# A change to a kernel

A Trainium2 kernel in raw Bass for eight cores. Each change is traced through the code before it is run; then its result is given, and at the end why.

## The kernel

This version passes the check below. Parts that the changes do not touch are left out, as marked.

~~~python
import math
import numpy as np
import ml_dtypes
import concourse.bass as bass
import concourse.mybir as mybir
from concourse.bass_utils import run_bass_kernel_spmd
F32 = mybir.dt.float32
BF16 = mybir.dt.bfloat16
I32 = mybir.dt.int32
AF = mybir.ActivationFunctionType
ALU = mybir.AluOpType
AX = mybir.AxisListType
S = 2048
DM = 2048
H = 16
NOPE = 128
RD = 64
VD = 128
QL = 768
KVL = 512
HID = 5632
NQ = 1024
HG = 4
NGRP = 4
SLOT_K = (8, 16)
SCALE = float(1.0 / math.sqrt(192.0))
LN_EPS = 1e-5
RMS_EPS = 1e-6
MAGIC = 8388608.0
WP = S + NQ
C_HI = 6.28125
C_MID = float(np.float32(2 * np.pi - C_HI))
C_LO = float(np.float64(2 * np.pi) - np.float64(C_HI) - np.float64(np.float32(C_MID)))
INV2PI = float(1.0 / (2 * np.pi))
LOG1E4_32 = float(np.log(10000.0) / 32.0)
class Count:
    def __init__(self, nc, name, table):
        self.guard = nc.semaphore(name)
        self.h = self.guard.__enter__()
        self.name, self.table, self.n = name, table, 0
    def up(self, *key, by=1):
        self.n += by
        self.table[(self.name,) + key] = self.n
        return self.h, by
    def dma(self, *key):
        return self.up(*key, by=16)
    def at(self, *key):
        return self.h, self.table.get((self.name,) + key, 1)
    def now(self):
        return self.h, self.n
class Alloc:
    def __init__(self, nc):
        self.nc = nc
        self.guards = {}
        self.order = {}
        self.k = 0
    def put(self, name, g):
        t = g.__enter__()
        self.guards[name] = g
        self.order[name] = self.k
        self.k += 1
        return t
    def sb(self, name, shape, dt, side=None):
        return self.put(name, self.nc.sbuf_tensor("%s__%d" % (name, self.k), shape, dt, side=side))
    def ps(self, name, shape):
        return self.put(name, self.nc.psum_tensor("%s__%d" % (name, self.k), shape, F32))
    def free(self, *names):
        for name in sorted(names, key=lambda n: -self.order[n]):
            self.guards.pop(name).__exit__(None, None, None)
            self.order.pop(name)
class Mem:
    pass
def dram(nc):
    d = Mem()
    def inp(name, shape, dt=F32):
        return nc.dram_tensor(name, shape, dt, kind="ExternalInput").ap()
    d.x_full = inp("x_full", [S, DM])
    d.x_q = inp("x_q", [NQ, DM])
# ... lines 79 to 88 left out
    d.w_o = inp("w_o", [H * VD, DM])
    d.wq_gate = inp("wq_gate", [HID, DM], I32)
    d.s_gate_t = inp("s_gate_t", [128, 44])
    d.wq_up = inp("wq_up", [HID, DM], I32)
    d.s_up_t = inp("s_up_t", [128, 44])
    d.wq_down = inp("wq_down", [DM, HID], I32)
    d.s_down_r = inp("s_down_r", [1, DM])
    d.y_out = nc.dram_tensor("y", [NQ, DM], F32, kind="ExternalOutput").ap()
    d.g_scr = nc.dram_tensor("g_scr", [HID, DM], BF16, kind="Internal").ap()
    d.u_scr = nc.dram_tensor("u_scr", [HID, DM], BF16, kind="Internal").ap()
    d.d_scr = nc.dram_tensor("d_scr", [DM, HID], BF16, kind="Internal").ap()
    d.x1_scr = nc.dram_tensor("x1_scr", [NQ, DM], F32, kind="Internal").ap()
    return d
def memory(nc):
    al, m = Alloc(nc), Mem()
    m.al = al
    sb, ps = al.sb, al.ps
    m.ones_col = sb("ones_col", [128, 1], BF16)
    m.ones_cf = sb("ones_cf", [128, 1], F32)
    m.epsln = sb("epsln", [128, 1], F32)
    m.epsrms = sb("epsrms", [128, 1], F32)
    m.ones_mat = sb("ones_mat", [128, 128], BF16)
    m.ones_rf = sb("ones_rf", [1, 128], F32)
    m.ones_rb = sb("ones_rb", [1, 512], BF16)
    m.sgate_c = sb("sgate_c", [128, 44], F32)
    m.sup_c = sb("sup_c", [128, 44], F32)
    m.gq_c = sb("gq_c", [128, 6], F32)
    m.gkv_c = sb("gkv_c", [128, 4], F32)
    m.gmeta_sb = sb("gmeta_sb", [1, 2], F32)
    m.gcol = sb("gcol", [128, 2], F32)
# ... lines 119 to 182 left out
    m.ctx = sb("ctx", [128, 16, NQ], BF16, side="right")
# ... lines 184 to 204 left out
    m.wo_sb = sb("wo_sb", [128, 16, DM], BF16, side="right")
    m.h2T = sb("h2T", [128, 16, NQ], BF16)
    m.xqst = sb("xqst", [128, 2, DM], F32, side="right")
    m.x1st = sb("x1st", [128, 2, DM], F32, side="right")
    m.h2st = sb("h2st", [128, 2, DM], BF16, side="right")
    m.sqstf = sb("sqstf", [128, DM], F32, side="right")
    m.st1f = sb("st1f", [128, 8], F32, side="right")
    m.ps_f = [ps("ps_f%d" % i, [128, 512]) for i in range(4)]
    al.free("ps_f3", "ps_f2", "ps_f1", "ps_f0")
    al.free("st1f", "sqstf", "h2st", "x1st", "xqst")
    al.free("wo_sb")
    al.free("ctx")
    m.sdbc = sb("sdbc", [128, DM], F32)
    m.nact = sb("nact", [1, NQ], BF16)
    m.x1r = sb("x1r", [128, 2, 512], F32)
    m.y1 = sb("y1", [128, 2, 512], F32)
    m.sdrow = sb("sdrow", [1, DM], F32)
    m.act_sb = sb("act_sb", [128, 44, NQ], BF16, side="right")
    m.slab = [sb("slab0", [128, 16, 512], BF16, side="right"),
              sb("slab1", [128, 16, 512], BF16, side="right")]
    m.gate_sb = sb("gate_sb", [128, 8, 512], BF16, side="right")
    m.dslab = [sb("dslab0", [128, 4, 512], BF16, side="right"),
               sb("dslab1", [128, 4, 512], BF16, side="right")]
    m.ps_g = [ps("ps_g0", [128, 512]), ps("ps_g1", [128, 512])]
    m.ps_u = [ps("ps_u0", [128, 512]), ps("ps_u1", [128, 512])]
    m.ps_as = ps("ps_as", [1, 1024])
    m.ps_sd = ps("ps_sd", [128, 512])
    al.free("ps_sd", "ps_as", "ps_u1", "ps_u0", "ps_g1", "ps_g0")
    m.ps_d = [ps("ps_d%d" % i, [128, 512]) for i in range(8)]
    return m
class Signals:
    def __init__(self, nc, table):
        def c(name):
            return Count(nc, name, table)
        self.pe, self.dve, self.act, self.pool = c("pe_done"), c("dve_done"), c("act_done"), c("pool_done")
        self.small = c("small_in")
        self.x_in = [c("x_in0"), c("x_in1")]
        self.turned = [c("turned0"), c("turned1")]
        self.weight_in = c("weight_in")
        self.weight0_in = c("weight0_in")
        self.cast_out = c("cast_out")
        self.moved = c("moved")
        self.x1_out = [c("x1_out0"), c("x1_out1")]
        self.slab_in = [c("slab_in0"), c("slab_in1")]
        self.dslab_in = [c("dslab_in0"), c("dslab_in1")]
        self.x1_in = [c("x1_in0"), c("x1_in1")]
        self.y_out = [c("y_out0"), c("y_out1")]
    def leave(self):
        every = [self.pe, self.dve, self.act, self.pool, self.small, *self.x_in, *self.turned, self.weight_in,
                 self.weight0_in, self.cast_out, self.moved, *self.x1_out, *self.slab_in, *self.dslab_in,
                 *self.x1_in, *self.y_out]
        for c in reversed(every):
            c.guard.__exit__(None, None, None)
def is_masked(sl, kc):
    return sl == 0 or kc >= 8
def sync_program(e, d, m, s):
# ... lines 261 to 266 left out
        src = d.x_full[w * 512:(w + 1) * 512, :] if w < 4 else d.x_q[(w - 4) * 512:(w - 3) * 512, :]
# ... lines 268 to 287 left out
    e.wait_ge(*s.pe.at("attention", NGRP - 1))
    e.wait_ge(*s.dve.at("ctx", NGRP - 1))
    e.wait_ge(*s.act.at("exp all", NGRP - 1))
    for tt in range(8):
        b = tt % 2
        if tt >= 2:
            e.wait_ge(*s.dve.at("x1", tt - 2, 3))
        e.dma_start(out=m.xqst[:, b:b + 1, :], in_=d.x_q[tt * 128:(tt + 1) * 128, :]).then_inc(*s.x_in[b].dma("ln2", tt))
        e.wait_ge(*s.dve.at("x1", tt, 3))
        e.dma_start(out=d.x1_scr[tt * 128:(tt + 1) * 128, :], in_=m.x1st[:, b:b + 1, :]).then_inc(*s.x1_out[b].dma(tt))
        e.wait_ge(*s.act.at("ln2 h", tt))
        e.dma_start(out=m.h2T[:, :, tt * 128:(tt + 1) * 128], in_=m.h2st[:, b:b + 1, :],
                    transpose=True).then_inc(*s.turned[b].dma("ln2", tt))
    e.dma_start(out=m.sdrow[:, :], in_=d.s_down_r).then_inc(*s.small.dma("s_down"))
    e.wait_ge(*s.dve.at("s_down"))
    for b in range(2):
        e.wait_ge(*s.x1_out[b].at(6 + b))
        e.wait_ge(*s.turned[b].at("ln2", 6 + b))
    e.wait_ge(*s.cast_out.at(NGRP - 1))
    for sec in range(11):
        for which in range(2):
            src = d.g_scr if which == 0 else d.u_scr
            if sec:
                e.wait_ge(*s.pe.at("gate up", sec - 1, which))
            e.dma_start(out=m.slab[which][:, :, :], in_=src[sec * 512:(sec + 1) * 512, :],
                        transpose=True).then_inc(*s.slab_in[which].dma(sec))
    for ds in range(4):
        for sec in range(11):
            i = ds * 11 + sec
            b = sec % 2
            if ds or sec >= 2:
                p = (ds, sec - 2) if sec >= 2 else (ds - 1, 10 if b == 0 else 9)
                e.wait_ge(*s.pe.at("down", *p))
            e.dma_start(out=m.dslab[b][:, :, :], in_=d.d_scr[ds * 512:(ds + 1) * 512, sec * 512:(sec + 1) * 512],
                        transpose=True).then_inc(*s.dslab_in[b].dma(i))
        for tt in range(8):
            b = tt % 2
            if ds or tt >= 2:
                p = (ds, tt - 2) if tt >= 2 else (ds - 1, 6 + b)
                e.wait_ge(*s.dve.at("y", *p))
            e.dma_start(out=m.x1r[:, b:b + 1, :],
                        in_=d.x1_scr[tt * 128:(tt + 1) * 128, ds * 512:(ds + 1) * 512]).then_inc(*s.x1_in[b].dma(ds, tt))
            e.wait_ge(*s.dve.at("y", ds, tt))
            e.dma_start(out=d.y_out[tt * 128:(tt + 1) * 128, ds * 512:(ds + 1) * 512],
                        in_=m.y1[:, b:b + 1, :]).then_inc(*s.y_out[b].dma(ds, tt))
    for b in range(2):
        e.wait_ge(*s.y_out[b].at(3, 6 + b))
def gpsimd_program(e, d, m, s):
    e.iota(m.iota_pq[:, :], [[-1, 512]], base=0, channel_multiplier=1,
           allow_small_or_imprecise_dtypes=True).then_inc(*s.pool.up("iota rows"))
    e.iota(m.invfr[:, :], [[0, 1]], base=0, channel_multiplier=1,
# ... lines 339 to 350 left out
    for g in range(NGRP):
# ... lines 352 to 361 left out
        e.wait_ge(*s.pe.at("norms", g))
        pieces = []
        for j in range(4):
            pieces.append((d.g_scr[j * 1408:(j + 1) * 1408, :], d.wq_gate[j * 1408:(j + 1) * 1408, :]))
            pieces.append((d.u_scr[j * 1408:(j + 1) * 1408, :], d.wq_up[j * 1408:(j + 1) * 1408, :]))
            pieces.append((d.d_scr[j * 512:(j + 1) * 512, :], d.wq_down[j * 512:(j + 1) * 512, :]))
        for dst, src in pieces[3 * g:3 * g + 3]:
            e.dma_start(out=dst, in_=src).then_inc(*s.cast_out.dma(g))
    e.wait_ge(*s.pe.at("attention", NGRP - 1))
    e.wait_ge(*s.dve.at("ctx", NGRP - 1))
    e.wait_ge(*s.act.at("exp all", NGRP - 1))
    e.dma_start(out=m.wo_sb[:, 0:8, :], in_=d.w_o[0:1024, :].rearrange("(c p) f -> p c f", p=128)).then_inc(*s.weight_in.dma("o 0"))
    e.dma_start(out=m.wo_sb[:, 8:16, :], in_=d.w_o[1024:2048, :].rearrange("(c p) f -> p c f", p=128)).then_inc(*s.weight_in.dma("o 1"))
def tensor_program(t, d, m, s):
# ... lines 376 to 385 left out
        ps = m.ps_c if w < 4 else m.ps_c2
# ... lines 387 to 511 left out
    t.wait_ge(*s.dve.at("ctx", NGRP - 1))
    t.wait_ge(*s.weight_in.at("o 1"))
    for tt in range(8):
        for ds in range(4):
            if tt:
                t.wait_ge(*s.dve.at("x1", tt - 1, ds))
            for c in range(16):
                i = t.matmul(m.ps_f[ds][:, :], m.ctx[:, c:c + 1, tt * 128:(tt + 1) * 128],
                             m.wo_sb[:, c:c + 1, ds * 512:(ds + 1) * 512], start=(c == 0), stop=(c == 15))
            i.then_inc(*pe.up("o", tt, ds))
    t.wait_ge(*s.small.at("s_down"))
    t.wait_ge(*s.dve.at("ln2 shift", 7))
    for j in range(4):
        if j:
            t.wait_ge(*s.dve.at("s_down piece", j - 1))
        t.matmul(m.ps_sd[:, :], m.ones_rf[0:1, 0:128], m.sdrow[0:1, j * 512:(j + 1) * 512],
                 start=True, stop=True).then_inc(*pe.up("s_down", j))
    for b in range(2):
        t.wait_ge(*s.turned[b].at("ln2", 6 + b))
    for sec in range(11):
        for which in range(2):
            t.wait_ge(*s.slab_in[which].at(sec))
            for hcl in range(4):
                hc = sec * 4 + hcl
                for nt in range(2):
                    pp = (m.ps_g if which == 0 else m.ps_u)[nt]
                    if hc:
                        t.wait_ge(*(s.act.at("silu", hc - 1, nt) if which == 0 else s.dve.at("act", hc - 1, nt)))
                    for c in range(16):
                        i = t.matmul(pp[:, :], m.slab[which][:, c:c + 1, hcl * 128:(hcl + 1) * 128],
                                     m.h2T[:, c:c + 1, nt * 512:(nt + 1) * 512], start=(c == 0), stop=(c == 15))
                    last = hcl == 3 and nt == 1
                    i.then_inc(*(pe.up("gate up", sec, which) if last else pe.up("gate" if which == 0 else "up", hc, nt)))
                    if which == 1:
                        t.wait_ge(*s.dve.at("act", hc, nt))
                        i = t.matmul(m.ps_as[0:1, nt * 512:(nt + 1) * 512], m.ones_col[:, 0:1],
                                     m.act_sb[:, hc:hc + 1, nt * 512:(nt + 1) * 512], start=(hc == 0), stop=(hc == 43))
                        if hc == 43:
                            i.then_inc(*pe.up("act sums", nt))
    t.wait_ge(*s.act.at("act sums"))
    for ds in range(4):
        for sec in range(11):
            t.wait_ge(*s.dslab_in[sec % 2].at(ds * 11 + sec))
            for j in range(4):
                hc = sec * 4 + j
                for tt in range(8):
                    if hc == 0 and ds:
                        t.wait_ge(*s.dve.at("y", ds - 1, tt))
                    i = t.matmul(m.ps_d[tt][:, :], m.act_sb[:, hc:hc + 1, tt * 128:(tt + 1) * 128],
                                 m.dslab[sec % 2][:, j:j + 1, :], start=(hc == 0), stop=False)
            i.then_inc(*pe.up("down", ds, sec))
        for tt in range(8):
            t.matmul(m.ps_d[tt][:, :], m.nact[0:1, tt * 128:(tt + 1) * 128], m.ones_rb[0:1, :],
                     start=False, stop=True).then_inc(*pe.up("down sum", ds, tt))
def score_index(g, sl, hl, kc):
    return (g * HG * sum(SLOT_K)) + sl * HG * SLOT_K[0] + hl * SLOT_K[sl] + kc
def vector_program(v, d, m, s):
    dve = s.dve
    def after():
        if dve.n:
            v.wait_ge(*dve.now())
    for tile, value in ((m.ones_col, 1.0), (m.ones_cf, 1.0), (m.epsln, LN_EPS), (m.epsrms, RMS_EPS), (m.kmaxn, 0.0),
                        (m.ones_mat, 1.0), (m.ones_rb, 1.0), (m.ones_rf, 1.0)):
# ... lines 575 to 577 left out
    for i in range(2):
# ... lines 579 to 593 left out
    for part in (C_HI, C_MID, C_LO):
        after()
        v.tensor_scalar(m.rt_t1[:, :], m.rt_k[:, :], part, None, ALU.mult).then_inc(*dve.up("part"))
# ... lines 597 to 772 left out
    for tt in range(8):
        b = tt % 2
        for ds in range(4):
            v.wait_ge(*s.pe.at("o", tt, ds))
            v.wait_ge(*s.x_in[b].at("ln2", tt))
            if tt >= 2:
                v.wait_ge(*s.x1_out[b].at(tt - 2))
                v.wait_ge(*s.act.at("ln2 h", tt - 2))
            after()
            v.tensor_add(m.x1st[:, b:b + 1, ds * 512:(ds + 1) * 512], m.ps_f[ds][:, :],
                         m.xqst[:, b:b + 1, ds * 512:(ds + 1) * 512]).then_inc(*dve.up("x1", tt, ds))
        if tt:
            v.wait_ge(*s.act.at("ln2 h", tt - 1))
        ln_stats(m.st1f, m.x1st[:, b:b + 1, :], "ln2", tt)
    for j in range(4):
        v.wait_ge(*s.pe.at("s_down", j))
        after()
        v.tensor_copy(m.sdbc[:, j * 512:(j + 1) * 512],
                      m.ps_sd[:, :]).then_inc(*(dve.up("s_down") if j == 3 else dve.up("s_down piece", j)))
    for b in range(2):
        v.wait_ge(*s.turned[b].at("ln2", 6 + b))
        v.wait_ge(*s.x1_out[b].at(6 + b))
    for hc in range(44):
        for nt in range(2):
            sec, last = hc // 4, hc % 4 == 3 and nt == 1
            v.wait_ge(*(s.pe.at("gate up", sec, 1) if last else s.pe.at("up", hc, nt)))
            v.wait_ge(*s.act.at("silu", hc, nt))
            gi = (hc % 4) * 2 + nt
            after()
            v.scalar_tensor_tensor(m.act_sb[:, hc:hc + 1, nt * 512:(nt + 1) * 512], m.ps_u[nt][:, :], m.sup_c[:, hc:hc + 1],
                                   m.gate_sb[:, gi:gi + 1, :], ALU.mult, ALU.mult).then_inc(*dve.up("act", hc, nt))
    for ds in range(4):
        for tt in range(8):
            b = tt % 2
            v.wait_ge(*s.pe.at("down sum", ds, tt))
            v.wait_ge(*s.x1_in[b].at(ds, tt))
            if ds or tt >= 2:
                p = (ds, tt - 2) if tt >= 2 else (ds - 1, 6 + b)
                v.wait_ge(*s.y_out[b].at(*p))
            after()
            v.tensor_mul(m.y1[:, b:b + 1, :], m.ps_d[tt][:, :], m.sdbc[:, ds * 512:(ds + 1) * 512]).then_inc(*dve.up("scaled", ds, tt))
            after()
            v.tensor_add(m.y1[:, b:b + 1, :], m.y1[:, b:b + 1, :], m.x1r[:, b:b + 1, :]).then_inc(*dve.up("y", ds, tt))
def scalar_program(a, d, m, s):
    act = s.act
    def after():
        if act.n:
            a.wait_ge(*act.now())
# ... lines 821 to 828 left out
    def ln(st, sq, xa, ha, key, i):
        after()
        a.activation(sq, xa, AF.Square, accum_out=st[:, 1:2]).then_inc(*act.up(key + " squares", i))
        a.wait_ge(*s.dve.at(key + " var", i))
        after()
        a.activation(st[:, 5:6], st[:, 3:4], AF.Sqrt, bias=m.epsln[:, 0:1]).then_inc(*act.up(key + " dev", i))
        a.wait_ge(*s.dve.at(key + " shift", i))
        after()
        if i >= 2:
            a.wait_ge(*s.turned[i % 2].at(key, i - 2))
        a.activation(ha, xa, AF.Identity, bias=st[:, 7:8], scale=st[:, 6:7]).then_inc(*act.up(key + " h", i))
# ... lines 840 to 846 left out
        ps = m.ps_c if w < 4 else m.ps_c2
# ... lines 848 to 898 left out
    for tt in range(8):
        b = tt % 2
        a.wait_ge(*s.dve.at("ln2 sum", tt))
        ln(m.st1f, m.sqstf[:, :], m.x1st[:, b:b + 1, :], m.h2st[:, b:b + 1, :], "ln2", tt)
    for b in range(2):
        a.wait_ge(*s.turned[b].at("ln2", 6 + b))
        a.wait_ge(*s.x1_out[b].at(6 + b))
    for sec in range(11):
        for hcl in range(4):
            hc = sec * 4 + hcl
            for nt in range(2):
                a.wait_ge(*(s.pe.at("gate up", sec, 0) if hcl == 3 and nt == 1 else s.pe.at("gate", hc, nt)))
                if sec:
                    a.wait_ge(*s.dve.at("act", hc - 4, nt))
                gi = hcl * 2 + nt
                after()
                a.activation(m.gate_sb[:, gi:gi + 1, :], (m.ps_g[nt])[:, :], AF.Silu,
                             scale=m.sgate_c[:, hc:hc + 1]).then_inc(*act.up("silu", hc, nt))
    for nt in range(2):
        a.wait_ge(*s.pe.at("act sums", nt))
    after()
    a.activation(m.nact[0:1, :], m.ps_as[0:1, :], AF.Copy, scale=-128.0).then_inc(*act.up("act sums"))
def lay_out(table):
    nc = bass.Bass("TRN2", target_bir_lowering=False)
    d, m, s = dram(nc), memory(nc), Signals(nc, table)
    with nc.Block() as block:
        block.sync(lambda e: sync_program(e, d, m, s))
        block.tensor(lambda e: tensor_program(e, d, m, s))
        block.vector(lambda e: vector_program(e, d, m, s))
        block.scalar(lambda e: scalar_program(e, d, m, s))
        block.gpsimd(lambda e: gpsimd_program(e, d, m, s))
    s.leave()
    return nc
def build_nc():
    table = {}
    lay_out(table)
    return lay_out(table)
_cache = {}
def kernel(**inputs):
    f = lambda k: np.ascontiguousarray(np.asarray(inputs[k], dtype=np.float32))
    x = f("L0_attn_x")
    w = {
# ... lines 941 to 951 left out
        "s_down_r": np.ascontiguousarray(f("L0_ffn_s_down").reshape(1, DM)),
        "wq_gate": np.ascontiguousarray(np.asarray(inputs["L0_ffn_wq_gate"], dtype=np.int32)),
        "wq_up": np.ascontiguousarray(np.asarray(inputs["L0_ffn_wq_up"], dtype=np.int32)),
        "wq_down": np.ascontiguousarray(np.asarray(inputs["L0_ffn_wq_down"], dtype=np.int32)),
# ... lines 956 to 983 left out
~~~

## The check

Each version is built for the chip and then run in the instruction-level simulator with its race detector on. The run must end, and the outputs must be finite and agree with the reference within bounds. A version can fail by a data race, a semaphore race, a deadlock, NaN or inf, wrong values, a read of memory that it has not written, or a refusal by the build. The simulator fills memory that was never written with NaN and refuses most reads of bytes that still belong to an earlier tile.

## Change 1, to the kernel above

~~~diff
--- before.py
+++ after.py
@@ -28,6 +28,11 @@
 RMS_EPS = 1e-6
 MAGIC = 8388608.0
 WP = S + NQ
+NH = HID // 128
+TOP = 229344
+STG = 3
+RING = 6
+AHEAD = 4
 C_HI = 6.28125
 C_MID = float(np.float32(2 * np.pi - C_HI))
 C_LO = float(np.float64(2 * np.pi) - np.float64(C_HI) - np.float64(np.float32(C_MID)))
@@ -44,6 +49,8 @@
         return self.h, by
     def dma(self, *key):
         return self.up(*key, by=16)
+    def also(self, *key):
+        self.table[(self.name,) + key] = self.n
     def at(self, *key):
         return self.h, self.table.get((self.name,) + key, 1)
     def now(self):
@@ -87,16 +94,13 @@
     d.w_uk = inp("w_uk", [KVL, H * NOPE])
     d.w_uv = inp("w_uv", [KVL, H * VD])
     d.w_o = inp("w_o", [H * VD, DM])
-    d.wq_gate = inp("wq_gate", [HID, DM], I32)
-    d.s_gate_t = inp("s_gate_t", [128, 44])
-    d.wq_up = inp("wq_up", [HID, DM], I32)
-    d.s_up_t = inp("s_up_t", [128, 44])
-    d.wq_down = inp("wq_down", [DM, HID], I32)
-    d.s_down_r = inp("s_down_r", [1, DM])
+    d.wg = inp("wg", [NH, 128, DM], I32)
+    d.s_gate_t = inp("s_gate_t", [128, NH])
+    d.wu = inp("wu", [NH, 128, DM], I32)
+    d.s_up_t = inp("s_up_t", [128, NH])
+    d.wd = inp("wd", [4, 11, 128, 2048], I32)
+    d.s_down_b = inp("s_down_b", [128, DM])
     d.y_out = nc.dram_tensor("y", [NQ, DM], F32, kind="ExternalOutput").ap()
-    d.g_scr = nc.dram_tensor("g_scr", [HID, DM], BF16, kind="Internal").ap()
-    d.u_scr = nc.dram_tensor("u_scr", [HID, DM], BF16, kind="Internal").ap()
-    d.d_scr = nc.dram_tensor("d_scr", [DM, HID], BF16, kind="Internal").ap()
     d.x1_scr = nc.dram_tensor("x1_scr", [NQ, DM], F32, kind="Internal").ap()
     return d
 def memory(nc):
@@ -109,12 +113,14 @@
     m.epsrms = sb("epsrms", [128, 1], F32)
     m.ones_mat = sb("ones_mat", [128, 128], BF16)
     m.ones_rf = sb("ones_rf", [1, 128], F32)
-    m.ones_rb = sb("ones_rb", [1, 512], BF16)
     m.sgate_c = sb("sgate_c", [128, 44], F32)
     m.sup_c = sb("sup_c", [128, 44], F32)
     m.gq_c = sb("gq_c", [128, 6], F32)
     m.gkv_c = sb("gkv_c", [128, 4], F32)
+    m.iden = sb("iden", [128, 128], BF16)
+    m.idif = sb("idif", [128, 128], F32)
     m.gmeta_sb = sb("gmeta_sb", [1, 2], F32)
+    m.st2 = [sb("st2%d" % i, [128, 32], F32) for i in range(2)]
     m.gcol = sb("gcol", [128, 2], F32)
     m.iota_pq = sb("iota_pq", [128, 512], F32)
     m.kmaxn = sb("kmaxn", [1, 16], F32)
@@ -202,36 +208,32 @@
             "sqs", "vtok", "kno", "qpe_ext", "q_no")
     al.free("wuv0_sb", "wuk0_sb", "wuq0_sb")
     al.free("kpe_sq", "kpe_ext", "kvT", "cq_sb", "masks")
-    m.wo_sb = sb("wo_sb", [128, 16, DM], BF16, side="right")
-    m.h2T = sb("h2T", [128, 16, NQ], BF16)
-    m.xqst = sb("xqst", [128, 2, DM], F32, side="right")
-    m.x1st = sb("x1st", [128, 2, DM], F32, side="right")
-    m.h2st = sb("h2st", [128, 2, DM], BF16, side="right")
-    m.sqstf = sb("sqstf", [128, DM], F32, side="right")
-    m.st1f = sb("st1f", [128, 8], F32, side="right")
-    m.ps_f = [ps("ps_f%d" % i, [128, 512]) for i in range(4)]
-    al.free("ps_f3", "ps_f2", "ps_f1", "ps_f0")
-    al.free("st1f", "sqstf", "h2st", "x1st", "xqst")
-    al.free("wo_sb")
-    al.free("ctx")
-    m.sdbc = sb("sdbc", [128, DM], F32)
-    m.nact = sb("nact", [1, NQ], BF16)
-    m.x1r = sb("x1r", [128, 2, 512], F32)
-    m.y1 = sb("y1", [128, 2, 512], F32)
-    m.sdrow = sb("sdrow", [1, DM], F32)
-    m.act_sb = sb("act_sb", [128, 44, NQ], BF16, side="right")
-    m.slab = [sb("slab0", [128, 16, 512], BF16, side="right"),
-              sb("slab1", [128, 16, 512], BF16, side="right")]
-    m.gate_sb = sb("gate_sb", [128, 8, 512], BF16, side="right")
-    m.dslab = [sb("dslab0", [128, 4, 512], BF16, side="right"),
-               sb("dslab1", [128, 4, 512], BF16, side="right")]
-    m.ps_g = [ps("ps_g0", [128, 512]), ps("ps_g1", [128, 512])]
-    m.ps_u = [ps("ps_u0", [128, 512]), ps("ps_u1", [128, 512])]
-    m.ps_as = ps("ps_as", [1, 1024])
-    m.ps_sd = ps("ps_sd", [128, 512])
-    al.free("ps_sd", "ps_as", "ps_u1", "ps_u0", "ps_g1", "ps_g0")
-    m.ps_d = [ps("ps_d%d" % i, [128, 512]) for i in range(8)]
+    second_memory(nc, m)
     return m
+def second_memory(nc, m):
+    def at(name, shape, dt, top_kb):
+        return nc.alloc_sbuf_tensor_at(name, shape, dt, offset=TOP - top_kb * 1024)
+    m.wo_sb = at("wo_sb", [128, 16, DM], BF16, 96)
+    m.act_sb = at("act_sb", [128, NH, NQ], BF16, 96)
+    m.sdbc = at("sdbc", [128, DM], F32, 8)
+    m.h2T = at("h2T", [128, 16, NQ], BF16, 128)
+    m.stg = [at("stg%d" % i, [128, 2048], I32, 152 - 8 * i) for i in range(STG)]
+    m.ring = [at("ring%d" % i, [128, 2048], BF16, 176 - 4 * i) for i in range(RING)]
+    m.x1t = [at("x1t%d" % i, [128, DM], F32, 192 - 8 * i) for i in range(2)]
+    m.x1r = [at("x1r%d" % i, [128, 512], F32, 192 - 2 * i) for i in range(4)]
+    m.y1 = [at("y1%d" % i, [128, 512], F32, 184 - 2 * i) for i in range(4)]
+    m.h2 = [at("h2%d" % i, [128, DM], BF16, 200 - 4 * i) for i in range(2)]
+    m.gate = [at("gate%d" % i, [128, NQ], BF16, 204 - 2 * i) for i in range(2)]
+    al = m.al
+    m.ps_o = [al.ps("ps_o%d" % i, [128, 512]) for i in range(6)]
+    m.ps_t = al.put("ps_t", nc.psum_tensor("ps_t__h2", [128, 16, 128], BF16))
+    al.free("ps_t", *["ps_o%d" % i for i in range(6)])
+    m.ps_gate, m.ps_up = [], []
+    for i in range(2):
+        m.ps_gate.append(al.ps("ps_gate%d" % i, [128, 1024]))
+        m.ps_up.append(al.ps("ps_up%d" % i, [128, 1024]))
+    al.free("ps_gate0", "ps_gate1", "ps_up0", "ps_up1")
+    m.ps_y = [al.ps("ps_y%d" % i, [128, 512]) for i in range(8)]
 class Signals:
     def __init__(self, nc, table):
         def c(name):
@@ -242,17 +244,16 @@
         self.turned = [c("turned0"), c("turned1")]
         self.weight_in = c("weight_in")
         self.weight0_in = c("weight0_in")
-        self.cast_out = c("cast_out")
+        self.wo_in = [c("wo_in%d" % i) for i in range(4)]
         self.moved = c("moved")
         self.x1_out = [c("x1_out0"), c("x1_out1")]
-        self.slab_in = [c("slab_in0"), c("slab_in1")]
-        self.dslab_in = [c("dslab_in0"), c("dslab_in1")]
-        self.x1_in = [c("x1_in0"), c("x1_in1")]
-        self.y_out = [c("y_out0"), c("y_out1")]
+        self.stg_in = [c("stg_in%d" % i) for i in range(STG)]
+        self.s_down_in = c("s_down_in")
+        self.x1_in = [c("x1_in%d" % i) for i in range(4)]
+        self.y_out = [c("y_out%d" % i) for i in range(4)]
     def leave(self):
         every = [self.pe, self.dve, self.act, self.pool, self.small, *self.x_in, *self.turned, self.weight_in,
-                 self.weight0_in, self.cast_out, self.moved, *self.x1_out, *self.slab_in, *self.dslab_in,
-                 *self.x1_in, *self.y_out]
+                 self.weight0_in, *self.wo_in, self.moved, *self.x1_out, *self.stg_in, self.s_down_in, *self.x1_in, *self.y_out]
         for c in reversed(every):
             c.guard.__exit__(None, None, None)
 def is_masked(sl, kc):
@@ -285,56 +286,12 @@
         for hl in range(HG):
             e.wait_ge(*s.dve.at("bound", g, hl))
             e.dma_start(out=m.qpe_ext[64:65, hl * NQ:(hl + 1) * NQ], in_=m.bnd_row[0:1, :]).then_inc(*s.moved.dma("bound", g, hl))
-    e.wait_ge(*s.pe.at("attention", NGRP - 1))
-    e.wait_ge(*s.dve.at("ctx", NGRP - 1))
-    e.wait_ge(*s.act.at("exp all", NGRP - 1))
-    for tt in range(8):
-        b = tt % 2
-        if tt >= 2:
-            e.wait_ge(*s.dve.at("x1", tt - 2, 3))
-        e.dma_start(out=m.xqst[:, b:b + 1, :], in_=d.x_q[tt * 128:(tt + 1) * 128, :]).then_inc(*s.x_in[b].dma("ln2", tt))
-        e.wait_ge(*s.dve.at("x1", tt, 3))
-        e.dma_start(out=d.x1_scr[tt * 128:(tt + 1) * 128, :], in_=m.x1st[:, b:b + 1, :]).then_inc(*s.x1_out[b].dma(tt))
-        e.wait_ge(*s.act.at("ln2 h", tt))
-        e.dma_start(out=m.h2T[:, :, tt * 128:(tt + 1) * 128], in_=m.h2st[:, b:b + 1, :],
-                    transpose=True).then_inc(*s.turned[b].dma("ln2", tt))
-    e.dma_start(out=m.sdrow[:, :], in_=d.s_down_r).then_inc(*s.small.dma("s_down"))
-    e.wait_ge(*s.dve.at("s_down"))
-    for b in range(2):
-        e.wait_ge(*s.x1_out[b].at(6 + b))
-        e.wait_ge(*s.turned[b].at("ln2", 6 + b))
-    e.wait_ge(*s.cast_out.at(NGRP - 1))
-    for sec in range(11):
-        for which in range(2):
-            src = d.g_scr if which == 0 else d.u_scr
-            if sec:
-                e.wait_ge(*s.pe.at("gate up", sec - 1, which))
-            e.dma_start(out=m.slab[which][:, :, :], in_=src[sec * 512:(sec + 1) * 512, :],
-                        transpose=True).then_inc(*s.slab_in[which].dma(sec))
-    for ds in range(4):
-        for sec in range(11):
-            i = ds * 11 + sec
-            b = sec % 2
-            if ds or sec >= 2:
-                p = (ds, sec - 2) if sec >= 2 else (ds - 1, 10 if b == 0 else 9)
-                e.wait_ge(*s.pe.at("down", *p))
-            e.dma_start(out=m.dslab[b][:, :, :], in_=d.d_scr[ds * 512:(ds + 1) * 512, sec * 512:(sec + 1) * 512],
-                        transpose=True).then_inc(*s.dslab_in[b].dma(i))
-        for tt in range(8):
-            b = tt % 2
-            if ds or tt >= 2:
-                p = (ds, tt - 2) if tt >= 2 else (ds - 1, 6 + b)
-                e.wait_ge(*s.dve.at("y", *p))
-            e.dma_start(out=m.x1r[:, b:b + 1, :],
-                        in_=d.x1_scr[tt * 128:(tt + 1) * 128, ds * 512:(ds + 1) * 512]).then_inc(*s.x1_in[b].dma(ds, tt))
-            e.wait_ge(*s.dve.at("y", ds, tt))
-            e.dma_start(out=d.y_out[tt * 128:(tt + 1) * 128, ds * 512:(ds + 1) * 512],
-                        in_=m.y1[:, b:b + 1, :]).then_inc(*s.y_out[b].dma(ds, tt))
-    for b in range(2):
-        e.wait_ge(*s.y_out[b].at(3, 6 + b))
+    sync_second(e, d, m, s)
 def gpsimd_program(e, d, m, s):
     e.iota(m.iota_pq[:, :], [[-1, 512]], base=0, channel_multiplier=1,
            allow_small_or_imprecise_dtypes=True).then_inc(*s.pool.up("iota rows"))
+    e.iota(m.idif[:, :], [[-1, 128]], base=0, channel_multiplier=1,
+           allow_small_or_imprecise_dtypes=True).then_inc(*s.pool.up("iota identity"))
     e.iota(m.invfr[:, :], [[0, 1]], base=0, channel_multiplier=1,
            allow_small_or_imprecise_dtypes=True).then_inc(*s.pool.up("iota freq"))
     e.iota(m.rt_ang[:, 0:S], [[1, S]], base=0, channel_multiplier=0,
@@ -359,19 +316,7 @@
                     .rearrange("(c p) f -> p c f", p=128)).then_inc(*count.dma("uk", g))
         e.dma_start(out=wuv[:, :, :], in_=d.w_uv[:, g * HG * VD:(g + 1) * HG * VD]
                     .rearrange("(c p) f -> p c f", p=128)).then_inc(*count.dma("uv", g))
-        e.wait_ge(*s.pe.at("norms", g))
-        pieces = []
-        for j in range(4):
-            pieces.append((d.g_scr[j * 1408:(j + 1) * 1408, :], d.wq_gate[j * 1408:(j + 1) * 1408, :]))
-            pieces.append((d.u_scr[j * 1408:(j + 1) * 1408, :], d.wq_up[j * 1408:(j + 1) * 1408, :]))
-            pieces.append((d.d_scr[j * 512:(j + 1) * 512, :], d.wq_down[j * 512:(j + 1) * 512, :]))
-        for dst, src in pieces[3 * g:3 * g + 3]:
-            e.dma_start(out=dst, in_=src).then_inc(*s.cast_out.dma(g))
-    e.wait_ge(*s.pe.at("attention", NGRP - 1))
-    e.wait_ge(*s.dve.at("ctx", NGRP - 1))
-    e.wait_ge(*s.act.at("exp all", NGRP - 1))
-    e.dma_start(out=m.wo_sb[:, 0:8, :], in_=d.w_o[0:1024, :].rearrange("(c p) f -> p c f", p=128)).then_inc(*s.weight_in.dma("o 0"))
-    e.dma_start(out=m.wo_sb[:, 8:16, :], in_=d.w_o[1024:2048, :].rearrange("(c p) f -> p c f", p=128)).then_inc(*s.weight_in.dma("o 1"))
+    gpsimd_second(e, d, m, s)
 def tensor_program(t, d, m, s):
     pe = s.pe
     t.wait_ge(*s.small.at("constants"))
@@ -509,60 +454,7 @@
                                      start=(k1 == 0), stop=(k1 == nk - 1))
                         last = sl == 1 and hl == HG - 1 and k1 == nk - 1
                         i.then_inc(*(pe.up("attention", g) if last else pe.up("values", i1)))
-    t.wait_ge(*s.dve.at("ctx", NGRP - 1))
-    t.wait_ge(*s.weight_in.at("o 1"))
-    for tt in range(8):
-        for ds in range(4):
-            if tt:
-                t.wait_ge(*s.dve.at("x1", tt - 1, ds))
-            for c in range(16):
-                i = t.matmul(m.ps_f[ds][:, :], m.ctx[:, c:c + 1, tt * 128:(tt + 1) * 128],
-                             m.wo_sb[:, c:c + 1, ds * 512:(ds + 1) * 512], start=(c == 0), stop=(c == 15))
-            i.then_inc(*pe.up("o", tt, ds))
-    t.wait_ge(*s.small.at("s_down"))
-    t.wait_ge(*s.dve.at("ln2 shift", 7))
-    for j in range(4):
-        if j:
-            t.wait_ge(*s.dve.at("s_down piece", j - 1))
-        t.matmul(m.ps_sd[:, :], m.ones_rf[0:1, 0:128], m.sdrow[0:1, j * 512:(j + 1) * 512],
-                 start=True, stop=True).then_inc(*pe.up("s_down", j))
-    for b in range(2):
-        t.wait_ge(*s.turned[b].at("ln2", 6 + b))
-    for sec in range(11):
-        for which in range(2):
-            t.wait_ge(*s.slab_in[which].at(sec))
-            for hcl in range(4):
-                hc = sec * 4 + hcl
-                for nt in range(2):
-                    pp = (m.ps_g if which == 0 else m.ps_u)[nt]
-                    if hc:
-                        t.wait_ge(*(s.act.at("silu", hc - 1, nt) if which == 0 else s.dve.at("act", hc - 1, nt)))
-                    for c in range(16):
-                        i = t.matmul(pp[:, :], m.slab[which][:, c:c + 1, hcl * 128:(hcl + 1) * 128],
-                                     m.h2T[:, c:c + 1, nt * 512:(nt + 1) * 512], start=(c == 0), stop=(c == 15))
-                    last = hcl == 3 and nt == 1
-                    i.then_inc(*(pe.up("gate up", sec, which) if last else pe.up("gate" if which == 0 else "up", hc, nt)))
-                    if which == 1:
-                        t.wait_ge(*s.dve.at("act", hc, nt))
-                        i = t.matmul(m.ps_as[0:1, nt * 512:(nt + 1) * 512], m.ones_col[:, 0:1],
-                                     m.act_sb[:, hc:hc + 1, nt * 512:(nt + 1) * 512], start=(hc == 0), stop=(hc == 43))
-                        if hc == 43:
-                            i.then_inc(*pe.up("act sums", nt))
-    t.wait_ge(*s.act.at("act sums"))
-    for ds in range(4):
-        for sec in range(11):
-            t.wait_ge(*s.dslab_in[sec % 2].at(ds * 11 + sec))
-            for j in range(4):
-                hc = sec * 4 + j
-                for tt in range(8):
-                    if hc == 0 and ds:
-                        t.wait_ge(*s.dve.at("y", ds - 1, tt))
-                    i = t.matmul(m.ps_d[tt][:, :], m.act_sb[:, hc:hc + 1, tt * 128:(tt + 1) * 128],
-                                 m.dslab[sec % 2][:, j:j + 1, :], start=(hc == 0), stop=False)
-            i.then_inc(*pe.up("down", ds, sec))
-        for tt in range(8):
-            t.matmul(m.ps_d[tt][:, :], m.nact[0:1, tt * 128:(tt + 1) * 128], m.ones_rb[0:1, :],
-                     start=False, stop=True).then_inc(*pe.up("down sum", ds, tt))
+    tensor_second(t, d, m, s)
 def score_index(g, sl, hl, kc):
     return (g * HG * sum(SLOT_K)) + sl * HG * SLOT_K[0] + hl * SLOT_K[sl] + kc
 def vector_program(v, d, m, s):
@@ -571,10 +463,12 @@
         if dve.n:
             v.wait_ge(*dve.now())
     for tile, value in ((m.ones_col, 1.0), (m.ones_cf, 1.0), (m.epsln, LN_EPS), (m.epsrms, RMS_EPS), (m.kmaxn, 0.0),
-                        (m.ones_mat, 1.0), (m.ones_rb, 1.0), (m.ones_rf, 1.0)):
+                        (m.ones_mat, 1.0), (m.ones_rf, 1.0)):
         after()
         v.memset(tile[:, :], value).then_inc(*dve.up("ones"))
     v.wait_ge(*s.pool.at("iota"))
+    after()
+    v.tensor_scalar(m.iden[:, :], m.idif[:, :], 0.0, None, ALU.is_equal).then_inc(*dve.up("identity"))
     for i in range(2):
         v.wait_ge(*s.pe.at("positions", i))
         after()
@@ -770,49 +664,7 @@
                 gh = g * HG + hl
                 v.scalar_tensor_tensor(m.ctx[:, gh:gh + 1, qs:qs + 512], m.ps_cx[hl % 2][:, :], 1.0, m.rec_sb[:, :],
                                        ALU.mult, ALU.mult).then_inc(*(dve.up("ctx", g) if last else dve.up("ctx", g, sl, hl)))
-    for tt in range(8):
-        b = tt % 2
-        for ds in range(4):
-            v.wait_ge(*s.pe.at("o", tt, ds))
-            v.wait_ge(*s.x_in[b].at("ln2", tt))
-            if tt >= 2:
-                v.wait_ge(*s.x1_out[b].at(tt - 2))
-                v.wait_ge(*s.act.at("ln2 h", tt - 2))
-            after()
-            v.tensor_add(m.x1st[:, b:b + 1, ds * 512:(ds + 1) * 512], m.ps_f[ds][:, :],
-                         m.xqst[:, b:b + 1, ds * 512:(ds + 1) * 512]).then_inc(*dve.up("x1", tt, ds))
-        if tt:
-            v.wait_ge(*s.act.at("ln2 h", tt - 1))
-        ln_stats(m.st1f, m.x1st[:, b:b + 1, :], "ln2", tt)
-    for j in range(4):
-        v.wait_ge(*s.pe.at("s_down", j))
-        after()
-        v.tensor_copy(m.sdbc[:, j * 512:(j + 1) * 512],
-                      m.ps_sd[:, :]).then_inc(*(dve.up("s_down") if j == 3 else dve.up("s_down piece", j)))
-    for b in range(2):
-        v.wait_ge(*s.turned[b].at("ln2", 6 + b))
-        v.wait_ge(*s.x1_out[b].at(6 + b))
-    for hc in range(44):
-        for nt in range(2):
-            sec, last = hc // 4, hc % 4 == 3 and nt == 1
-            v.wait_ge(*(s.pe.at("gate up", sec, 1) if last else s.pe.at("up", hc, nt)))
-            v.wait_ge(*s.act.at("silu", hc, nt))
-            gi = (hc % 4) * 2 + nt
-            after()
-            v.scalar_tensor_tensor(m.act_sb[:, hc:hc + 1, nt * 512:(nt + 1) * 512], m.ps_u[nt][:, :], m.sup_c[:, hc:hc + 1],
-                                   m.gate_sb[:, gi:gi + 1, :], ALU.mult, ALU.mult).then_inc(*dve.up("act", hc, nt))
-    for ds in range(4):
-        for tt in range(8):
-            b = tt % 2
-            v.wait_ge(*s.pe.at("down sum", ds, tt))
-            v.wait_ge(*s.x1_in[b].at(ds, tt))
-            if ds or tt >= 2:
-                p = (ds, tt - 2) if tt >= 2 else (ds - 1, 6 + b)
-                v.wait_ge(*s.y_out[b].at(*p))
-            after()
-            v.tensor_mul(m.y1[:, b:b + 1, :], m.ps_d[tt][:, :], m.sdbc[:, ds * 512:(ds + 1) * 512]).then_inc(*dve.up("scaled", ds, tt))
-            after()
-            v.tensor_add(m.y1[:, b:b + 1, :], m.y1[:, b:b + 1, :], m.x1r[:, b:b + 1, :]).then_inc(*dve.up("y", ds, tt))
+    vector_second(v, d, m, s)
 def scalar_program(a, d, m, s):
     act = s.act
     def after():
@@ -896,28 +748,231 @@
                     a.activation(m.p_sb[:, kc % 3:kc % 3 + 1, :], m.ps_sT[kc % 2][:, :], AF.Exp,
                                  scale=SCALE).then_inc(*act.up("exp", it))
         act.table[("act_done", "exp all", g)] = act.n
+    scalar_second(a, d, m, s)
+def ring_free(s, i):
+    return s.pe.at("used", i - RING)
+def sync_second(e, d, m, s):
+    e.wait_ge(*s.pe.at("attention", NGRP - 1))
+    e.wait_ge(*s.dve.at("ctx", NGRP - 1))
+    e.wait_ge(*s.act.at("exp all", NGRP - 1))
+    def weights(i):
+        if i >= STG:
+            e.wait_ge(*s.dve.at("cast", i - STG))
+        if i < 2 * NH:
+            src = (d.wg if i % 2 == 0 else d.wu)[i // 2, :, :]
+        else:
+            src = d.wd[(i - 2 * NH) // 11, (i - 2 * NH) % 11, :, :]
+        e.dma_start(out=m.stg[i % STG][:, :], in_=src).then_inc(*s.stg_in[i % STG].dma(i))
     for tt in range(8):
         b = tt % 2
-        a.wait_ge(*s.dve.at("ln2 sum", tt))
-        ln(m.st1f, m.sqstf[:, :], m.x1st[:, b:b + 1, :], m.h2st[:, b:b + 1, :], "ln2", tt)
-    for b in range(2):
-        a.wait_ge(*s.turned[b].at("ln2", 6 + b))
-        a.wait_ge(*s.x1_out[b].at(6 + b))
-    for sec in range(11):
-        for hcl in range(4):
-            hc = sec * 4 + hcl
-            for nt in range(2):
-                a.wait_ge(*(s.pe.at("gate up", sec, 0) if hcl == 3 and nt == 1 else s.pe.at("gate", hc, nt)))
-                if sec:
-                    a.wait_ge(*s.dve.at("act", hc - 4, nt))
-                gi = hcl * 2 + nt
-                after()
-                a.activation(m.gate_sb[:, gi:gi + 1, :], (m.ps_g[nt])[:, :], AF.Silu,
-                             scale=m.sgate_c[:, hc:hc + 1]).then_inc(*act.up("silu", hc, nt))
-    for nt in range(2):
-        a.wait_ge(*s.pe.at("act sums", nt))
-    after()
-    a.activation(m.nact[0:1, :], m.ps_as[0:1, :], AF.Copy, scale=-128.0).then_inc(*act.up("act sums"))
+        if tt >= 2:
+            e.wait_ge(*s.act.at("ln2 h", tt - 2))
+            e.wait_ge(*s.x1_out[b].at(tt - 2))
+        e.dma_start(out=m.x1t[b][:, :], in_=d.x_q[tt * 128:(tt + 1) * 128, :]).then_inc(*s.x_in[b].dma("ln2", tt))
+        if tt < STG:
+            weights(tt)
+    for i in range(STG, 2 * NH + 44):
+        weights(i)
+def gpsimd_second(e, d, m, s):
+    e.wait_ge(*s.pe.at("attention", NGRP - 1))
+    e.wait_ge(*s.dve.at("ctx", NGRP - 1))
+    e.wait_ge(*s.act.at("exp all", NGRP - 1))
+    for ds in range(4):
+        e.dma_start(out=m.wo_sb[:, :, ds * 512:(ds + 1) * 512],
+                    in_=d.w_o[:, ds * 512:(ds + 1) * 512].rearrange("(c p) f -> p c f", p=128)).then_inc(*s.wo_in[ds].dma("o"))
+    for tt in range(8):
+        e.wait_ge(*s.dve.at("x1", tt, 3))
+        e.dma_start(out=d.x1_scr[tt * 128:(tt + 1) * 128, :], in_=m.x1t[tt % 2][:, :]).then_inc(*s.x1_out[tt % 2].dma(tt))
+    e.wait_ge(*s.pe.at("o", 7, 3))
+    e.dma_start(out=m.sdbc[:, :], in_=d.s_down_b).then_inc(*s.s_down_in.dma("s_down"))
+    e.wait_ge(*s.x1_out[0].at(6))
+    e.wait_ge(*s.x1_out[1].at(7))
+    e.wait_ge(*s.act.at("ln2 h", 7))
+    for ds in range(4):
+        for tt in range(8):
+            i = ds * 8 + tt
+            b = i % 4
+            if i >= 4:
+                e.wait_ge(*s.dve.at("y", i - 4))
+                e.dma_start(out=d.y_out[((i - 4) % 8) * 128:((i - 4) % 8 + 1) * 128, (i - 4) // 8 * 512:((i - 4) // 8 + 1) * 512],
+                            in_=m.y1[b][:, :]).then_inc(*s.y_out[b].dma(i - 4))
+            e.dma_start(out=m.x1r[b][:, :],
+                        in_=d.x1_scr[tt * 128:(tt + 1) * 128, ds * 512:(ds + 1) * 512]).then_inc(*s.x1_in[b].dma(i))
+    for i in range(28, 32):
+        b = i % 4
+        e.wait_ge(*s.dve.at("y", i))
+        e.dma_start(out=d.y_out[(i % 8) * 128:(i % 8 + 1) * 128, 1536:2048], in_=m.y1[b][:, :]).then_inc(*s.y_out[b].dma(i))
+    for i in range(28, 32):
+        e.wait_ge(*s.y_out[i % 4].at(i))
+def o_bank(tt, ds):
+    return (tt * 4 + ds + 4) % 6
+def tensor_second(t, d, m, s):
+    pe = s.pe
+    def turn(tt):
+        t.wait_ge(*s.act.at("ln2 h", tt))
+        if tt:
+            t.wait_ge(*s.dve.at("h2T", tt - 1))
+            t.wait_ge(*s.act.at("h2T", tt - 1))
+        for c in range(16):
+            i = t.transpose(m.ps_t[:, c, :], m.h2[tt % 2][:, c * 128:(c + 1) * 128], m.iden[:, :])
+            if c in (7, 15):
+                i.then_inc(*pe.up("h2 turned", tt, c // 8))
+    t.wait_ge(*s.dve.at("ctx", NGRP - 1))
+    for tt in range(8):
+        for ds in range(4):
+            if tt == 0:
+                t.wait_ge(*s.wo_in[ds].at("o"))
+            n = tt * 4 + ds
+            if n >= 6:
+                t.wait_ge(*s.dve.at("x1", (n - 6) // 4, (n - 6) % 4))
+            for c in range(16):
+                i = t.matmul(m.ps_o[o_bank(tt, ds)][:, :], m.ctx[:, c:c + 1, tt * 128:(tt + 1) * 128],
+                             m.wo_sb[:, c:c + 1, ds * 512:(ds + 1) * 512], start=(c == 0), stop=(c == 15))
+            i.then_inc(*pe.up("o", tt, ds))
+        if tt:
+            turn(tt - 1)
+    def gate_up(hc, which, nt):
+        g = 2 * hc + which
+        pp = (m.ps_up if which else m.ps_gate)[hc % 2]
+        for c in range(16):
+            i = t.matmul(pp[:, nt * 512:(nt + 1) * 512], m.ring[g % RING][:, c * 128:(c + 1) * 128],
+                         m.h2T[:, c:c + 1, nt * 512:(nt + 1) * 512], start=(c == 0), stop=(c == 15))
+        return i
+    t.wait_ge(*s.dve.at("h2T", 3))
+    t.wait_ge(*s.act.at("h2T", 3))
+    t.wait_ge(*s.dve.at("x1", 7, 3))
+    for which in range(2):
+        t.wait_ge(*s.dve.at("cast", which))
+        gate_up(0, which, 0)
+    turn(7)
+    t.wait_ge(*s.dve.at("h2T", 7))
+    t.wait_ge(*s.act.at("h2T", 7))
+    for hc in range(NH):
+        for which in range(2):
+            g = 2 * hc + which
+            if hc:
+                t.wait_ge(*s.dve.at("cast", g))
+            if hc >= 2:
+                t.wait_ge(*(s.dve.at("act", hc - 2) if which else s.act.at("silu", hc - 2)))
+            for nt in range(1 if hc == 0 else 0, 2):
+                i = gate_up(hc, which, nt)
+            i.then_inc(*pe.up("gate up", hc, which))
+            pe.also("used", g)
+    for ds in range(4):
+        g0 = 2 * NH + ds * 11
+        def part(s0, s1, tt):
+            for sec in range(s0, s1):
+                for j in range(4):
+                    hc = sec * 4 + j
+                    i = t.matmul(m.ps_y[tt][:, :], m.act_sb[:, hc:hc + 1, tt * 128:(tt + 1) * 128],
+                                 m.ring[(g0 + sec) % RING][:, j * 512:(j + 1) * 512], start=(hc == 0), stop=(hc == NH - 1))
+            return i
+        t.wait_ge(*s.dve.at("cast", g0))
+        t.wait_ge(*s.dve.at("cast", g0 + 1))
+        for tt in range(8):
+            if ds:
+                t.wait_ge(*s.dve.at("y", (ds - 1) * 8 + tt))
+            elif tt == 0:
+                t.wait_ge(*s.dve.at("act", NH - 2))
+            elif tt == 4:
+                t.wait_ge(*s.dve.at("act", NH - 1))
+            i = part(0, 2, tt)
+        i.then_inc(*pe.up("used", g0))
+        pe.also("used", g0 + 1)
+        for sec in range(2, 9):
+            t.wait_ge(*s.dve.at("cast", g0 + sec))
+            for j in range(4):
+                hc = sec * 4 + j
+                for tt in range(8):
+                    i = t.matmul(m.ps_y[tt][:, :], m.act_sb[:, hc:hc + 1, tt * 128:(tt + 1) * 128],
+                                 m.ring[(g0 + sec) % RING][:, j * 512:(j + 1) * 512], start=False, stop=False)
+            i.then_inc(*pe.up("used", g0 + sec))
+        t.wait_ge(*s.dve.at("cast", g0 + 9))
+        t.wait_ge(*s.dve.at("cast", g0 + 10))
+        for tt in range(8):
+            part(9, 11, tt).then_inc(*pe.up("y", ds * 8 + tt))
+        pe.also("used", g0 + 9)
+        pe.also("used", g0 + 10)
+def vector_second(v, d, m, s):
+    dve = s.dve
+    def cast(i):
+        v.wait_ge(*s.stg_in[i % STG].at(i))
+        if i >= RING:
+            v.wait_ge(*ring_free(s, i))
+        v.tensor_scalar(m.ring[i % RING][:, :], m.stg[i % STG][:, :], -128.0, None, ALU.add).then_inc(*dve.up("cast", i))
+    v.wait_ge(*s.act.at("exp all", NGRP - 1))
+    for tt in range(8):
+        b = tt % 2
+        st = m.st2[b]
+        for ds in range(4):
+            v.wait_ge(*s.pe.at("o", tt, ds))
+            if ds == 0:
+                v.wait_ge(*s.x_in[b].at("ln2", tt))
+            xp = m.x1t[b][:, ds * 512:(ds + 1) * 512]
+            v.tensor_add(xp, m.ps_o[o_bank(tt, ds)][:, :], xp).then_inc(*dve.up("x1", tt, ds))
+            v.wait_ge(*dve.now())
+            v.bn_stats(st[:, ds * 6:(ds + 1) * 6], xp).then_inc(*dve.up("x1 stats", tt, ds))
+        v.wait_ge(*dve.now())
+        v.bn_aggr(st[:, 24:26], st[:, 0:24]).then_inc(*dve.up("ln2 var", tt))
+        if tt:
+            h2t_left(v, m, s, tt - 1)
+        if tt < AHEAD:
+            cast(tt)
+        v.wait_ge(*s.act.at("ln2 dev", tt))
+        v.reciprocal(st[:, 27:28], st[:, 26:27]).then_inc(*dve.up("ln2 rdev", tt))
+        v.wait_ge(*dve.now())
+        v.tensor_scalar(st[:, 28:29], st[:, 24:25], st[:, 27:28], -1.0, ALU.mult, ALU.mult).then_inc(*dve.up("ln2 shift", tt))
+    h2t_left(v, m, s, 7)
+    for hc in range(NH):
+        for g in (2 * hc + AHEAD, 2 * hc + AHEAD + 1):
+            cast(g)
+        v.wait_ge(*s.pe.at("gate up", hc, 1))
+        v.wait_ge(*s.act.at("silu", hc))
+        v.scalar_tensor_tensor(m.act_sb[:, hc, :], m.ps_up[hc % 2][:, :], m.sup_c[:, hc:hc + 1], m.gate[hc % 2][:, :],
+                               ALU.mult, ALU.mult).then_inc(*dve.up("act", hc))
+    v.wait_ge(*s.s_down_in.at("s_down"))
+    for ds in range(4):
+        for sec in range(11):
+            i = 2 * NH + ds * 11 + sec + AHEAD
+            if i < 2 * NH + 44:
+                cast(i)
+        for tt in range(8):
+            i = ds * 8 + tt
+            b = i % 4
+            v.wait_ge(*s.pe.at("y", i))
+            if i >= 4:
+                v.wait_ge(*s.y_out[b].at(i - 4))
+            v.tensor_mul(m.y1[b][:, :], m.ps_y[tt][:, :], m.sdbc[:, ds * 512:(ds + 1) * 512]).then_inc(*dve.up("scaled", i))
+            v.wait_ge(*s.x1_in[b].at(i))
+            v.wait_ge(*dve.now())
+            v.tensor_add(m.y1[b][:, :], m.y1[b][:, :], m.x1r[b][:, :]).then_inc(*dve.up("y", i))
+def h2t_left(v, m, s, tt):
+    v.wait_ge(*s.pe.at("h2 turned", tt, 0))
+    v.tensor_copy(m.h2T[:, 0:8, tt * 128:(tt + 1) * 128], m.ps_t[:, 0:8, :]).then_inc(*s.dve.up("h2T", tt))
+def scalar_second(a, d, m, s):
+    act = s.act
+    def h2t_right(tt):
+        a.wait_ge(*s.pe.at("h2 turned", tt, 1))
+        a.activation(m.h2T[:, 8:16, tt * 128:(tt + 1) * 128], m.ps_t[:, 8:16, :], AF.Copy).then_inc(*act.up("h2T", tt))
+    for tt in range(8):
+        b = tt % 2
+        st = m.st2[b]
+        a.wait_ge(*s.dve.at("ln2 var", tt))
+        a.activation(st[:, 26:27], st[:, 25:26], AF.Sqrt, bias=m.epsln[:, 0:1]).then_inc(*act.up("ln2 dev", tt))
+        a.wait_ge(*s.dve.at("ln2 shift", tt))
+        if tt >= 2:
+            a.wait_ge(*s.pe.at("h2 turned", tt - 2, 1))
+        a.activation(m.h2[b][:, :], m.x1t[b][:, :], AF.Identity, bias=st[:, 28:29],
+                     scale=st[:, 27:28]).then_inc(*act.up("ln2 h", tt))
+        if tt:
+            h2t_right(tt - 1)
+    h2t_right(7)
+    for hc in range(NH):
+        a.wait_ge(*s.pe.at("gate up", hc, 0))
+        if hc >= 2:
+            a.wait_ge(*s.dve.at("act", hc - 2))
+        a.activation(m.gate[hc % 2][:, :], m.ps_gate[hc % 2][:, :], AF.Silu,
+                     scale=m.sgate_c[:, hc:hc + 1]).then_inc(*act.up("silu", hc))
 def lay_out(table):
     nc = bass.Bass("TRN2", target_bir_lowering=False)
     d, m, s = dram(nc), memory(nc), Signals(nc, table)
@@ -933,6 +988,12 @@
     table = {}
     lay_out(table)
     return lay_out(table)
+def up_tiles(w):
+    w = np.asarray(w, dtype=np.int32).reshape(NH, 128, 16, 128)
+    return np.ascontiguousarray(w.transpose(0, 3, 2, 1)).reshape(NH, 128, DM)
+def down_tiles(w):
+    w = np.asarray(w, dtype=np.int32).reshape(4, 512, 11, 4, 128)
+    return np.ascontiguousarray(w.transpose(0, 2, 4, 3, 1)).reshape(4, 11, 128, 2048)
 _cache = {}
 def kernel(**inputs):
     f = lambda k: np.ascontiguousarray(np.asarray(inputs[k], dtype=np.float32))
@@ -949,10 +1010,10 @@
         "g_kv_t": np.ascontiguousarray(f("L0_attn_g_kv").reshape(4, 128).T),
         "s_gate_t": np.ascontiguousarray(f("L0_ffn_s_gate").reshape(44, 128).T),
         "s_up_t": np.ascontiguousarray(f("L0_ffn_s_up").reshape(44, 128).T),
-        "s_down_r": np.ascontiguousarray(f("L0_ffn_s_down").reshape(1, DM)),
-        "wq_gate": np.ascontiguousarray(np.asarray(inputs["L0_ffn_wq_gate"], dtype=np.int32)),
-        "wq_up": np.ascontiguousarray(np.asarray(inputs["L0_ffn_wq_up"], dtype=np.int32)),
-        "wq_down": np.ascontiguousarray(np.asarray(inputs["L0_ffn_wq_down"], dtype=np.int32)),
+        "s_down_b": np.ascontiguousarray(np.broadcast_to(f("L0_ffn_s_down").reshape(1, DM), (128, DM))),
+        "wg": up_tiles(inputs["L0_ffn_wq_gate"]),
+        "wu": up_tiles(inputs["L0_ffn_wq_up"]),
+        "wd": down_tiles(inputs["L0_ffn_wq_down"]),
     }
     if "nc" not in _cache:
         _cache["nc"] = build_nc()
~~~

### Trace

1. Hunks in the diff's order.
- Constants NH=44, TOP, STG=3, RING=6, AHEAD=4. `Count.also` names the current count a second time.
- `dram`: weights become pretiled int32 inputs `wg`, `wu`, `wd`, plus `s_down_b`; the three bf16 scratches go.
- `memory`: `iden`, `idif`, `st2` come in and `ones_rb` goes. `second_memory` puts `wo_sb`, `act_sb`, `sdbc`, `h2T`, `stg`, `ring`, `x1t`, `x1r`, `y1`, `h2`, `gate` at fixed offsets, with PSUM `ps_o` (6), `ps_t`, `ps_gate`/`ps_up`, `ps_y`.
- Signals: `wo_in`, `stg_in` (3), `s_down_in`, four-way `x1_in`/`y_out`.
- The engines' tails move to `*_second`; gpsimd loses the casting DMAs and their `norms` wait, and gains one iota.
- Host: `up_tiles`, `down_tiles`.

2. Placement, counted down from TOP in KiB: `act_sb` is 44*1024*2 = 88 KiB, so 96..8. `wo_sb` is 64 KiB, 96..32. `sdbc` 8..0, `h2T` 128..96, `stg` 152..128, `ring` 176..152, `x1t` 192..176, `h2` 200..192, `gate` 204..200. `x1r`+`y1` reuse 192..176. Does `act_sb` or `sdbc` hit the live `ctx`? `ctx` is 32 KiB on the right side; its exact place is in lines left out. The `sdbc` load waits `s.pe.at("o", 7, 3)`, and `act_sb` is written only after `gate up` on PE, behind every "o" matmul. The Trainium skill's TensorE page says that matmuls complete in program order, so the `ctx` and `wo_sb` readers are finished. The sum at the low end cannot be formed from the printed lines.

3. Host layouts. `wg[h, p, c*128+o]` holds w[h*128+o, c*128+p]: stationary slice c has contraction p and output o, matching `m.h2T[:, c, ...]`. `wd[ds, sec, p, j*512+f]` holds w[ds*512+f, sec*512+j*128+p], matching `act_sb` chunk sec*4+j. These agree. The -128 shift, formerly made with `nact`, is now in the cast: integers small enough to be exact in bf16 if the weights are bytes.

4. PSUM. `ps_o` fills six banks; `ps_t` is 16*128*2 = 4096 bytes, two banks. DVE copies chunks 0:8 (first bank) after `("h2 turned", tt, 0)`, while PE writes 8..15 in the other. ACT reads the second bank after `(tt, 1)`. Does the next turn overwrite early? `turn` waits both `h2T` counts of tt-1. For `ps_o`, n = 6 (tt=1, ds=2) uses bank (6+4)%6 = 4, which n = 0 used, and waits `x1 (0,0)`. Both reuse paths are ordered.

5. New operands. `iden` comes from `is_equal` on `idif`; its iota precedes the awaited `pool "iota"`, and that count includes the earlier increment. PE reaches the identity only after `act "ln2 h"`, which depends on later DVE work. The transpose output is bf16 into bf16 PSUM, which the PSUM page permits for transposes: unit step and even runs of 128. The `st2` tiles are reused at tt+2 only after `x_in`, whose DMA waits `ln2 h` of tt, the last reader.

6. Now the SP queue beside the DVE queue. Does each cast find its load issued? SP's loop runs tt = 0..7: `if tt >= 2` it waits `act "ln2 h", tt - 2` and `x1_out` of tt-2, loads `x1t`, and `if tt < STG: weights(tt)`. So weights 0, 1, 2 go out at tt = 0, 1, 2. Weights 3 comes from `for i in range(STG, 2 * NH + 44)`, after the whole loop.

7. DVE first trips. tt=0: adds, stats, `bn_aggr`, cast(0) waits `stg_in0` >= 16, issued at SP tt=0. tt=1: `h2t_left(0)`, cast(1) waits `stg_in1` >= 16. tt=2: cast(2) waits `stg_in2` >= 16; SP reaches tt=2 once `ln2 h 0` and the store of row block 0 are done, both available. These proceed.

8. DVE tt=3: AHEAD is 4, so `if tt < AHEAD: cast(tt)` calls cast(3), which starts with `v.wait_ge(*s.stg_in[i % STG].at(i))`. That is `stg_in0` at key 3, the second DMA on that counter, value 32. Only weights(0) has raised it, to 16. Can SP reach weights(3)? It must finish tt=3, 4, 5, 6, 7. tt=3 needs `ln2 h 1` and tt=4 needs `ln2 h 2`: both come from earlier DVE trips. tt=5 needs `e.wait_ge(*s.act.at("ln2 h", 3))`.

9. Is `ln2 h 3` reachable without DVE passing cast(3)? ACT does `a.wait_ge(*s.dve.at("ln2 shift", tt))` before the Identity activation. In DVE's program the `reciprocal` and `ln2 shift` of tt=3 stand after `cast(tt)`. DVE waits in its own stream, so shift 3 cannot be issued. The cycle is: DVE cast(3) needs SP weights(3); SP needs ACT `ln2 h 3`; ACT needs DVE `ln2 shift 3`, behind cast(3). Could another increment lift `stg_in0` to 32? Only `weights` increments it. The default of 1 in `Count.at` does not rescue it: `build_nc` lays out twice, so the key is in the table on the second pass.

10. Remaining places. PE stalls later, in `turn(3)` after o(4,*), as a consequence. The gate/up phase uses four double banks with waits on `silu`/`act` of hc-2; ring reuse waits `used` of i-6. The `y1`/`x1r` slots wait `y_out` and `y` of i-4. No earlier fault shows in these. The removed gpsimd wait on `norms` may have held back weight loads for the next g; the neighbouring lines of gpsimd_program are left out, so nothing is concluded. `alloc_sbuf_tensor_at` is a builder call whose checks are not visible.

11. Weighing: the wait cycle of steps 8 and 9 holds on every schedule, at the fourth row block of the second layer norm. A refusal by the build or a race from the dropped `norms` wait is possible only through unseen lines. The forecast is a run that stops with DVE at cast(3), SP at tt=5 and ACT waiting for `ln2 shift 3`.

Verdict before the run: it deadlocks (chance of passing: 3 in 100).

### Result

The version deadlocked.

~~~text
DeadlockException: Deadlock detected!
simulate(): machine quiescent with 5 timeline(s) still parked — deadlock:
  Core 0: ACT waits for DVE, DVE waits for SP, SP waits for ACT.
  Core 0: ACT is stuck at I-15931 (EventSemaphore, just before kernel.py:965): dve_done (Sem101) is 1028 and must be >= 1031. DVE I-12975 (TensorScalarPtr, kernel.py:902) would add 1, but comes 1 instruction after I-12974, where DVE is stuck; 287 more instructions would add to it.
  Core 0: DVE is stuck at I-12974 (EventSemaphore, just before kernel.py:902): stg_in0 (Sem118) is 16 and must be >= 32. SP I-278 (DMACopy, kernel.py:765) would add 16, but comes 10 instructions after I-268, where SP is stuck; 42 more instructions would add to it.
  Core 0: SP is stuck at I-268 (EventSemaphore, just before kernel.py:771): act_done (Sem102) is 583 and must be >= 584. ACT I-15933 (Activation, kernel.py:965) would add 1, but comes 2 instructions after I-15931, where ACT is stuck; 58 more instructions would add to it.
  Core 0: PL is stuck at I-16141 (EventSemaphore, just before kernel.py:785): dve_done (Sem101) is 1028 and must be >= 1038. DVE I-12975 (TensorScalarPtr, kernel.py:902) would add 1, but comes 1 instruction after I-12974, where DVE is stuck; 287 more instructions would add to it.
  Core 0: PE is stuck at I-5488 (EventSemaphore, just before kernel.py:817): act_done (Sem102) is 583 and must be >= 584. ACT I-15933 (Activation, kernel.py:965) would add 1, but comes 2 instructions after I-15931, where ACT is stuck; 58 more instructions would add to it.
~~~

## Trying a fix

Steps 8 and 9 found it: DVE needs `stg_in0` at 32 and sees 16, as only `weights(0)` ran; SP holds `weights(3)` behind tt=5's `ln2 h` 3 (`act_done` 583, needs 584); ACT needs `dve_done` 1031 and sees 1028. Load prologue and `AHEAD` must agree; `y1` also needs `x1_in` first.

~~~diff
--- before.py
+++ after.py
@@ -770,7 +770,7 @@
             e.wait_ge(*s.x1_out[b].at(tt - 2))
         e.dma_start(out=m.x1t[b][:, :], in_=d.x_q[tt * 128:(tt + 1) * 128, :]).then_inc(*s.x_in[b].dma("ln2", tt))
-        if tt < STG:
+        if tt < AHEAD:
             weights(tt)
-    for i in range(STG, 2 * NH + 44):
+    for i in range(AHEAD, 2 * NH + 44):
         weights(i)
 def gpsimd_second(e, d, m, s):
@@ -941,8 +941,8 @@
             b = i % 4
             v.wait_ge(*s.pe.at("y", i))
+            v.wait_ge(*s.x1_in[b].at(i))
             if i >= 4:
                 v.wait_ge(*s.y_out[b].at(i - 4))
             v.tensor_mul(m.y1[b][:, :], m.ps_y[tt][:, :], m.sdbc[:, ds * 512:(ds + 1) * 512]).then_inc(*dve.up("scaled", i))
-            v.wait_ge(*s.x1_in[b].at(i))
             v.wait_ge(*dve.now())
             v.tensor_add(m.y1[b][:, :], m.y1[b][:, :], m.x1r[b][:, :]).then_inc(*dve.up("y", i))
~~~

At tt=3 SP issues `weights(3)` after `cast` 0, which DVE finished in its first trip, so the cycle opens. Waiting for `x1_in` before the multiply also orders `y1` after the last `x1_out` reads of the same bytes; its loads need only `y` of i-4, so no new cycle arises. The later phases never ran, and the fixed offsets and the dropped `norms` wait rest on unprinted lines. A pass is likelier than not. Chance of passing: 80 in 100.

The patched version passed the check.

The pass confirms that an earlier `weights(3)` opens the cycle; the patched version was not run on a chip. The first hunk cures it. The second, untested alone, makes the multiply wait for a load that it does not read; `s_down_in`, whose load is queued behind the `x1_out` stores, may already order `y1` after their reads, so that `y1` "needs" `x1_in` first is not shown. "only `weights(0)` ran" holds for `stg_in0`. "must agree": issuing `weights(3)` at tt=4 would do. "need only": `x1_out` and `ln2 h` 7 also. `norms` was guesswork.

## Why change 1 failed

The code decides the case: each engine's stream stops at an unmet wait, so a load must be issued before any wait that can clear only after the load's consumer has run. Before the change the gpsimd DMAs cast the gate, up and down weights into DRAM scratch, so the second layer norm waited for none of these. A chip would hang as well (not run); the Trainium skill's page on debugging hangs names unsatisfiable semaphore waits as a cause.

The trace in hindsight. The forecast was right, by the real cause. Steps 6 to 9 decided it, and they hold: the message confirms the counter's values and the waits of SP and ACT, while the three interleaved loads and four casts stand in the printed code. In step 3, "formerly made with `nact`" holds for the down projection alone: the old gate and up matmuls, as printed, had no such term. Step 10 says that the `y1` slots wait for `y_out`, but the first four have no such wait, and step 2 has `y1` reuse the bytes of `x1t`; the step did not trace what orders those writes after the last stores. Step 2 left the low-end memory sum and the place of `ctx` to left-out lines, and step 10 left the dropped `norms` wait open. The patched version keeps both unchanged, so in the simulator neither fails the check; that says nothing of the chip. Step 3 left open whether the weights are bytes; the pass shows only that the cast is close enough for the tested inputs.

To carry over. When a change prefetches through a staging ring, count the loads that the issuing queue places before each wait against the consumes that the other engine places before the event ending that wait; here AHEAD casts stood against STG loads.
